# A change to a kernel

A Trainium2 kernel in raw Bass. Each change is traced through the code before it is run; then its result is given, and at the end why.

## The inputs

From the reference program:

~~~python
kernel_name = 'mk_adaln_attn_ffn_d1_seqx_r4_54a91e'
~~~

The reference program's inputs, by name, type and shape:

~~~text
x: float32 [32, 256, 256]
cond_1024: float32 [32, 256]
L0_cond_W1: float32 [256, 256]
L0_cond_b1: float32 [256]
L0_cond_W2: float32 [256, 256]
L0_cond_b2: float32 [256]
L0_attn_Wq: float32 [256, 256]
L0_attn_Wk: float32 [256, 256]
L0_attn_Wv: float32 [256, 256]
L0_attn_Wo: float32 [256, 256]
L0_cond2_base_layer: float32 [256, 256]
L0_cond2_w1: float32 [256, 256]
L0_cond2_b1: float32 [256]
L0_cond2_w2: float32 [256, 4096]
L0_cond2_b2: float32 [4096]
L0_cond2_ln_g: float32 [256]
L0_cond2_ln_b: float32 [256]
L0_ffn_ln1_weight: float32 [256]
L0_ffn_ln1_bias: float32 [256]
L0_ffn_ln2_weight: float32 [256]
L0_ffn_ln2_bias: float32 [256]
L0_ffn_qkv_weight: float32 [384, 256]
L0_ffn_proj_weight: float32 [256, 256]
L0_ffn_router_weight: float32 [256, 8]
L0_ffn_moe_w1: float32 [8, 256, 512]
L0_ffn_moe_w2: float32 [8, 512, 256]
~~~

## The kernel

This version passes the check below. Parts that the changes do not touch are left out, as marked.

~~~python
from contextlib import ExitStack
from itertools import chain
import numpy as np
import concourse.bass as bass
from concourse import mybir
F32 = mybir.dt.float32
F32R = mybir.dt.float32r
BF16 = mybir.dt.bfloat16
I32 = mybir.dt.int32
ALU = mybir.AluOpType
ACT = mybir.ActivationFunctionType
AX = mybir.AxisListType
P = 128
S, T, D = 32, 256, 256
DC = D // P
TC = T // P
RANK = 8
STACK = 3 * RANK
NH, NKV, HD = 16, 4, 16
JQ = NH // NKV
QKV = NKV * (JQ + 2) * HD
E, K, F = 8, 2, 512
FC = F // P
N = S * T
CAP = -(-N * K * 5 // (E * 4))
U1 = 2
I1 = S // U1
TG = P // S
G = T // TG
# ... lines 30 to 32 left out
BT = 512
TB = BT // P
HT = BT // 2
EARLY = 8
UNITS = (N * K + E * (HT - 1)) // HT
FULLS = 28
# ... lines 39 to 43 left out
NR = 4
PIECE = 512
PIECES = D * F // (P * PIECE)
ROW = D + 2 + E
# ... lines 48 to 52 left out
BATCHES = [(4 * m, 4) for m in range(8)]
# ... lines 54 to 62 left out
HELD = 2 * sum(n for _, n in BATCHES[EARLY_BATCH + 1:])
BATCH = 8
C_ID, C_TRI, C_CAUSAL = 0, P, 2 * P
# ... lines 66 to 69 left out
C_RESET = C_BASE + E
C_STRICT = C_RESET + E * G
# ... lines 72 to 83 left out
    order = np.zeros((P, 3, P), np.float32)
# ... lines 85 to 99 left out
    tok = np.stack([p[:, None] + np.arange(G) * P, s[:, None] * T + t[:, None] + np.arange(G) * TG], 2).astype(np.int32)
    return c, tok, order
class Chain:
    def __init__(self, eng, sem, base=0):
        self.eng, self.sem, self.base, self.n = eng, sem, base, 0
    def step(self, ins):
        ins.then_inc(self.sem, 1)
        self.n += 1
    def wait(self):
        self.eng.wait_ge(self.sem, self.base + self.n)
    def link(self, ins):
        self.step(ins)
        self.wait()
# ... lines 113 to 124 left out
    for _ in range(NEWTON):
# ... lines 126 to 135 left out
def inverse_root(nc, chain, var, tmp, seed):
    for _ in inverse_root_steps(nc, chain, var, tmp, seed):
        pass
    chain.wait()
    return tmp[:, 3 - NEWTON % 2]
# ... lines 141 to 181 left out
    filled, ends, left = (work[k][:] for k in ("filled", "ends", "left"))
# ... lines 183 to 210 left out
    full, half = slice(0, FULLS - EARLY), slice(FULLS - EARLY, n)
    filled, upto, ends, ends1, left = (work[k][:] for k in ("filled", "upto", "ends", "ends1", "left"))
# ... lines 213 to 269 left out
class Program:
    def __init__(self, nc, ctx, dram):
        self.nc, self.ctx, self.d = nc, ctx, dram
        sb = lambda name, shape, dt=F32: ctx.enter_context(nc.sbuf_tensor(name, shape, dt))
        self.cst = sb("cst", [P, C_N])
        self.ident = self.cst[:, C_ID:C_ID + P]
        self.identb = sb("identb", [P, P], BF16)
        self.identr = sb("identr", [P, P], F32R)
        self.trib = sb("trib", [P, P], BF16)
        self.causalb = sb("causalb", [P, TG, NKV, S], BF16)
        self.gate = sb("gate", [P, DC, S])
        parts = lambda name, shape: tuple(sb(f"{name}_{part}", shape, F32R) for part in ("high", "low"))
        self.Wa = parts("Wa", [P, DC, D])
        self.Wc = parts("Wc", [P, DC, D])
        self.base = sb("base", [P, DC, D])
        self.wqkv = parts("wqkv", [P, DC, QKV])
        self.wproj = sb("wproj", [P, DC, D])
        self.wroute = sb("wroute", [P, DC, E])
        self.bqkv = sb("bqkv", [P, DC + 1])
        self.ln2 = sb("ln2", [P, 2, DC])
        self.tok = sb("tok", [P, G, 2], I32)
        self.order = sb("order", [P, 3, P], BF16)
        self.strictb = sb("strictb", [P, P], BF16)
        self.onesb = sb("onesb", [P, P], BF16)
# ... lines 294 to 298 left out
        self.table = sb("table", [P, 2, NBLK], I32)
        self.owner = sb("owner", [P, NBLK, E])
        self.lower, self.upper = sb("lower", [P, NBLK]), sb("upper", [P, NBLK])
# ... lines 302 to 307 stand in the diff
        self.slots = nc.dram_tensor("slot_rows", (E * N + BT, ROW), F32, kind="Internal").ap()
    def prefetch(self, ctx):
        sb = lambda name, shape, dt=F32: ctx.enter_context(self.nc.sbuf_tensor(name, shape, dt))
        self.w1, self.w2 = [sb(f"w1e{k}", [P, PIECES, PIECE]) for k in range(2)], sb("w2e", [P, PIECES, PIECE])
# ... lines 312 to 315 left out
    def fetch_x(self, sp, m):
        i, tb = ORDER[m], SIZE[m] // P
        at = sp.value_load(self.table[0:1, 0, i:i + 1], min_val=0, max_val=E * N)
        sp.sem_inc(self.passed, 1)
        sp.dma_start(self.xr[m % NX][:, 0:tb], self.slots[bass.ds(at, SIZE[m]), :].rearrange("(t p) c -> p t c", p=P)
                     ).then_inc(self.x_in[m % NX], 16)
    def fetch_w(self, sp, m, name, dst, arrived):
        i = ORDER[m]
# ... lines 324 to 525 stand in the diff
        sem = pr.sem
        sems = lambda name: [sem(f"{name}{u}") for u in range(U1)]
        places = range(U1)
        bank = lambda name: [ctx.enter_context(nc.psum_tensor(f"{name}{u}", [P, 512], F32)) for u in places]
        pa, pb, pc, pd = (bank(n) for n in ("pa", "pb", "pc", "pd"))
        bufs = lambda name, shape, dt=F32: [sb(f"{name}{u}", shape, dt) for u in places]
        parts = lambda name, shape: [tuple(sb(f"{name}{u}_{part}", shape, F32R) for part in ("high", "low"))
# ... lines 533 to 535 left out
        stack = bufs("stack", [STACK, 2, D])
        uT = parts("uT", [P, DC, T])
        qT = parts("qT", [P, DC, T])
        vv = bufs("vv", [P, TC, D])
        pz = bufs("pz", [P, T + P])
        pT = bufs("pT", [P, T + P])
        x12 = bufs("x12_", [P, TC, 2, D])
        x1T = parts("x1T", [P, DC, T])
        layer = parts("layer", [P, DC, D])
        whole = bufs("whole", [P, DC, D])
        nrm = bufs("nrm1_", [P, TC, D])
        nT = parts("nT1_", [P, DC, T])
        nmax, den, rden = (sb(n, [P, U1, TC]) for n in ("nmax", "den", "rden"))
        stats = sb("stats1", [P, U1, TC, 6])
        mv = sb("mv1", [P, U1, TC, 2])
        spread, rstd, half, shift = (sb(n, [P, U1, TC]) for n in ("spread1", "rstd1", "half1", "shift1"))
# ... lines 552 to 554 left out
        pe_did = {n: sem(f"pe_{n}_") for n in "layer qT nT x1T score v kv q pT x2 y".split()}
        dve_did = {n: sem(f"dve_{n}_") for n in "x1 layer qT nT x1T max rden u kv st mv shift".split()}
        act_did = {n: sem(f"act_{n}_") for n in "layer qT nT x1T exp v uh q pT x2 nrm".split()}
# ... lines 558 to 571 stand in the diff
                        after(sp, pe_did["layer"], k - 1, u)
                        sp.dma_start(stack[u][:], pr.stacks[seq(k, u)]).then_inc(stack_in[u], 16)
                if has(k - 1):
                    for u in places:
                        after(sp, dve_did["x1"], k - 1, u)
                        sp.dma_start(dst[seq(k - 1, u), 0], x12[u][:, :, 0, :]).then_inc(stored1[u], 16)
                if has(k):
                    for u in places:
                        after(sp, dve_did["x1"], k - 1, u)
                        sp.dma_start(x[u][:], src[seq(k, u)]).then_inc(x_in[u], 16)
                if has(k + 2):
                    for u in places:
                        after(sp, dve_did["u"], k + 1, u)
                        sp.dma_start(xT[u][:], d["xT"][seq(k + 2, u)]).then_inc(xT_in[u], 16)
                if has(k - 1):
# ... lines 587 to 599 stand in the diff
                return ins
            def turns(out, src):
                for c in range(DC):
# ... lines 603 to 605 left out
            def step(k, has):
                if has(k - 1):
                    for u in places:
                        pe.wait_ge(stack_in[u], 16 * k)
                        after(pe, act_did["q"], k - 3, u)
                        after(pe, dve_did["x1T"], k - 2, u)
                        for c in range(DC):
                            out = pc[u][:, c * D:(c + 1) * D]
# ... lines 614 to 619 stand in the diff
                        after(pe, act_did["v"], k - 1, u)
                        for mc in range(DC):
                            ins = product(pb[u][:, mc * T:(mc + 1) * T], T, pr.Wa, uT[u],
                                          lambda a, c: a[:, c, mc * P:(mc + 1) * P], lambda b, c: b[:, c, :])
                        ins.then_inc(pe_did["qT"], 1)
                if has(k - 2):
                    for u in places:
                        after(pe, act_did["nrm"], k - 2, u)
                        after(pe, act_did["x2"], k - 2, u)
                        turns(pd[u], lambda r, c: nrm[u][:, r, c * P:(c + 1) * P]).then_inc(pe_did["nT"], 1)
                if has(k - 1):
                    for u in places:
                        after(pe, dve_did["x1"], k - 1, u)
                        after(pe, dve_did["layer"], k - 1, u)
                        turns(pc[u], lambda r, c: x12[u][:, r, 0, c * P:(c + 1) * P]).then_inc(pe_did["x1T"], 1)
# ... lines 635 to 662 left out
                if has(k):
                    for u in places:
# ... lines 665 to 667 left out
                        ins.then_inc(pe_did["pT"], 1)
# ... lines 669 to 677 left out
                if has(k):
                    for u in places:
                        after(pe, act_did["pT"], k, u)
                        after(pe, act_did["v"], k, u)
                        t.matmul(pa[u][:, 0:D], pT[u][:, 0:P], vv[u][:, 0, :], start=True, stop=True)
                        for c in range(TC):
# ... lines 684 to 693 stand in the diff
                        after(act, dve_did["layer"], k - 1, u)
                        after(act, pe_did["x2"], k - 2, u)
                        a.copy(flat(layer[u][0]), flat(whole[u])).then_inc(act_did["layer"], 1)
                if has(k):
                    for u in places:
                        after(act, pe_did["qT"], k, u)
                        a.copy(flat(qT[u][0]), pb[u][:]).then_inc(act_did["qT"], 1)
                if has(k - 2):
                    for u in places:
                        after(act, pe_did["nT"], k - 2, u)
                        a.copy(flat(nT[u][0]), pd[u][:]).then_inc(act_did["nT"], 1)
                if has(k - 1):
                    for u in places:
                        after(act, pe_did["x1T"], k - 1, u)
                        a.copy(flat(x1T[u][0]), pc[u][:]).then_inc(act_did["x1T"], 1)
                if has(k):
                    for u in places:
                        after(act, dve_did["max"], k, u)
                        for r in range(TC):
                            cols = slice(r * P, r * P + (r + 1) * P)
# ... lines 714 to 719 left out
                if has(k + 1):
                    for u in places:
                        act.wait_ge(xT_in[u], 16 * (k + 2))
                        after(act, pe_did["v"], k, u)
                        for c in range(DC):
                            s = seq(k + 1, u)
                            ins = a.activation(uT[u][0][:, c, :], xT[u][:, c, :], ACT.Copy,
                                               scale=pr.gate[:, c, s:s + 1])
# ... lines 728 to 736 left out
                if has(k):
                    for u in places:
                        after(act, pe_did["pT"], k, u)
                        a.copy(pT[u][:], pa[u][:, 0:T + P]).then_inc(act_did["pT"], 1)
                if has(k - 1):
# ... lines 742 to 747 left out
                    for u in places:
                        after(act, dve_did["shift"], k - 1, u)
                        for c in range(TC):
# ... lines 751 to 757 stand in the diff
            g.memset(half[:], -0.5).then_inc(halved, 1)
            pool.wait_ge(halved, 1)
            def step(k, has):
                if has(k - 1):
                    for u in places:
                        after(pool, act_did["layer"], k - 1, u)
                        g.tensor_tensor(flat(layer[u][1]), flat(whole[u]), flat(layer[u][0]).bitcast(F32), ALU.subtract
                                        ).then_inc(pool_did["layer"], 1)
                    for u in places:
                        after(pool, dve_did["mv"], k - 1, u)
                        g.tensor_scalar(spread[:, u, :], mv[:, u, :, 1], LN_EPS, None, ALU.add
                                        ).then_inc(pool_did["spread"], 1)
                        after(pool, pool_did["spread"], k - 1, u)
# ... lines 771 to 780 stand in the diff
                if has(k - 1):
                    for u in places:
# ... lines 783 to 791 left out
                    for u in places:
                        after(dve, pe_did["layer"], k - 1, u)
                        after(dve, pool_did["layer"], k - 2, u)
                        v.tensor_tensor(flat(whole[u]), pc[u][:], flat(pr.base), ALU.add).then_inc(dve_did["layer"], 1)
                if has(k):
                    for u in places:
                        after(dve, act_did["qT"], k, u)
                        rest(flat(qT[u][1]), pb[u][:], flat(qT[u][0])).then_inc(dve_did["qT"], 1)
# ... lines 800 to 831 left out
                if has(k - 1):
                    for u in places:
# ... lines 834 to 841 left out
                        ins.then_inc(dve_did["mv"], 1)
                    for u in places:
                        after(dve, pool_did["rstd"], k - 1, u)
                        after(dve, dve_did["mv"], k - 1, u)
# ... lines 846 to 852 stand in the diff
        sb = lambda name, shape, dt=F32: ctx.enter_context(nc.sbuf_tensor(name, shape, dt))
        sem = pr.sem
        sems = lambda name: [sem(f"{name}{u}") for u in range(U2)]
        bank = lambda name: [ctx.enter_context(nc.psum_tensor(f"{name}{u}", [P, 512], F32)) for u in range(U2)]
        ps_s, ps_w, ps_v, ps_h = (bank(n) for n in ("gs", "gw", "gv", "gh"))
# ... lines 858 to 865 left out
        x12 = bufs("xg", [P, 2, D])
        h1 = bufs("h1", [P, D])
        res = bufs("res", [P, D])
        nT = bufs("nT", [P, DC, P])
        nmax, den = (sb(n, [P, U2, TG * NKV]) for n in ("gmax", "gden"))
        stats = sb("stats2", [P, U2, 6])
        mv = sb("mv2", [P, U2, 2])
        spread, rstd, half, shift = (sb(n, [P, U2]) for n in ("spread", "rstd", "half", "shift"))
# ... lines 874 to 885 left out
        before = sb("before", [P, E, BATCH + 1], BF16)
# ... lines 887 to 898 left out
        def pipeline(eng, step):
            for k in range(-1, I2 + DEPTH + 3):
                step(k, lambda j: 0 <= j < I2)
# ... lines 902 to 909 left out
        block = ctx.enter_context(nc.Block(no_gpsimd_drain=True))
        @block.sync
        def _(sp):
            src = pr.x12.rearrange("(g t) s k n -> g (t s) (k n)", t=TG)
            dst = pr.d["out"].rearrange("(g t) s n -> g (t s) n", t=TG)
            def load(j, u):
                sp.dma_start(x12[u][:].rearrange("p k n -> p (k n)"),
                             src[bass.ds(group(j, u), 1)].rearrange("a p n -> (a p) n")).then_inc(x_in[u], 16)
            def store(j, u):
                after(sp, pool_did["res"], j, u)
                sp.sem_inc(pr.passed, 1)
                sp.dma_start(dst[bass.ds(group(j, u), 1)].rearrange("a p n -> (a p) n"), res[u][:]
                             ).then_inc(stored[u], 16)
            for u in places:
                load(0, u)
            with sp.Fori(0, I2 - 1) as j:
                for u in places:
                    store(j, u)
                    load(j + 1, u)
            sp.wait_ge(pr.planned, 1)
            sp.wait_ge(pr.scattered[0], 16 * K * 2 * sum(n for _, n in BATCHES[:EARLY_BATCH + 1]))
            pr.fetch_x(sp, 0)
            pr.fetch_w(sp, 0, "moe_w1", pr.w1[0], pr.w1_in[0])
            pr.fetch_x(sp, 1)
            pr.fetch_w(sp, 0, "moe_w2", pr.w2, pr.w2_in)
            pr.fetch_w(sp, 1, "moe_w1", pr.w1[1], pr.w1_in[1])
            for u in places:
                store(I2 - 1, u)
            for u in places:
                sp.wait_ge(stored[u], 16 * I2)
# ... lines 940 to 950 left out
                    g.tensor_tensor(rstd[:], spread[:], half[:], ALU.pow).then_inc(pool_did["rstd"], 2)
# ... lines 952 to 1300 left out
def experts(pr):
    nc, d = pr.nc, pr.d
    with ExitStack() as ctx:
        sb = lambda name, shape, dt=F32: ctx.enter_context(nc.sbuf_tensor(name, shape, dt))
        sem = pr.sem
        ph = [ctx.enter_context(nc.psum_tensor(f"ph_{f}", [P, BT], F32)) for f in range(FC)]
        pt = [ctx.enter_context(nc.psum_tensor(f"pt_{c}", [P, BT], F32)) for c in range(DC)]
        py = [ctx.enter_context(nc.psum_tensor(f"py_{c}", [P, 2, D], F32)) for c in range(TB // 2)]
        xr, w1, w2 = pr.xr, pr.w1, pr.w2
# ... lines 1310 to 1320 left out
        order = pr.order
# ... lines 1322 to 1333 left out
        added, settled = sem("added"), sem("settled")
# ... lines 1335 to 1340 left out
        block = ctx.enter_context(nc.Block(no_gpsimd_drain=True))
        @block.sync
        def _(sp):
            def load_x(m):
                if m >= NX:
                    sp.wait_ge(turned, m - NX + 1)
                    sp.wait_ge(fixing, SETTLE * (m - NX + 1))
                if m == EARLY:
                    sp.wait_ge(tabled, 1)
                    sp.wait_ge(pr.scattered[1], 16 * K * 2 * sum(n for _, n in BATCHES[EARLY_BATCH + 1:]))
                pr.fetch_x(sp, m)
            def load_w1(m):
                if m >= 2:
                    sp.wait_ge(w1_low, (m - 1) * PIECES)
                if m == EARLY:
                    sp.wait_ge(tabled, 1)
                pr.fetch_w(sp, m, "moe_w1", pr.w1[m % 2], pr.w1_in[m % 2])
            def load_w2(m):
                sp.wait_ge(w2_low, m * PIECES)
                pr.fetch_w(sp, m, "moe_w2", pr.w2, pr.w2_in)
            load_x(AHEAD - 1)
            for m in range(NBLK):
                if m + 2 < NBLK:
                    load_w1(m + 2)
                if m + 1 < NBLK:
                    load_w2(m + 1)
                if m + AHEAD < NBLK:
                    load_x(m + AHEAD)
        @block.gpsimd
        def _(pool):
            g = nc.gpsimd
            out = d["out"].rearrange("t s n -> (t s) n")
            for j in range(LATE):
                for c in range(K):
                    g.indirect_dma_start(
                        out=pr.slots, out_offset=bass.IndirectOffsetOnAxis(ap=pr.slot[:, c, G - LATE + j:G - LATE + j + 1], axis=0),
                        in_=pr.rows[:, G - LATE + j, :], in_offset=None, bounds_check=E * N - 1, oob_is_err=False,
                    ).then_inc(pr.scattered[1], 16)
            for m in range(NBLK):
                pool.wait_ge(y_did, m + 1)
                for t in range(SIZE[m] // P):
                    g.indirect_dma_start(
                        out=out, out_offset=bass.IndirectOffsetOnAxis(ap=row[m % NR][:, t:t + 1], axis=0),
                        in_=y[m % 2][:, t, :], in_offset=None, bounds_check=N - 1, oob_is_err=False,
                        compute_op=ALU.add).then_inc(added, 16)
                pool.wait_ge(added, 16 * DONE[m + 1])
                pool.sem_inc(settled, 1)
# ... lines 1388 to 1503 left out
        def _(dve):
# ... lines 1505 to 1578 left out
            wide = [a[:].rearrange("p t n -> p (t n)") for a in py]
# ... lines 1580 to 1631 left out
                    next(plan, None)
_INS = ["x", "cond_1024", "L0_cond_W1", "L0_cond_b1", "L0_cond_W2", "L0_cond_b2", "L0_attn_Wq", "L0_attn_Wk",
        "L0_attn_Wv", "L0_attn_Wo", "L0_cond2_base_layer", "L0_cond2_w1", "L0_cond2_b1", "L0_cond2_w2",
# ... lines 1635 to 1651 stand in the diff
            experts(pr)
def kernel(**inputs):
    import concourse.bacc as bacc
    from concourse.bass_utils import run_bass_kernel_spmd
    nc = bacc.Bacc("TRN2", target_bir_lowering=False, num_devices=1)
    table, tok, order = constants()
    arrays = {name: np.ascontiguousarray(inputs[name]) for name in _INS}
# ... lines 1659 to 1664 stand in the diff
    arrays["condT"] = by_rows(arrays["cond_1024"].T)
    arrays["xT"] = np.ascontiguousarray(arrays["x"].transpose(0, 2, 1).reshape(S, DC, P, T).transpose(0, 2, 1, 3))
    proj = arrays["L0_ffn_proj_weight"].reshape(D, NKV, JQ // 2, 2, HD)
# ... lines 1668 to 1672 left out
        arrays[name] = np.ascontiguousarray(w.reshape(E, P, PIECES, PIECE))
    for name in ("L0_cond2_w2", "L0_cond2_b2"):
        a = arrays[name].reshape(-1, 2, D, RANK)
        arrays[name] = np.ascontiguousarray(a.transpose(0, 1, 3, 2).reshape(-1, 2 * D * RANK))
# ... lines 1677 to 1681 left out
    arrays = {f"in_{name}": a for name, a in arrays.items()}
    r = run_bass_kernel_spmd(nc, [arrays], core_ids=[0])
    return np.ascontiguousarray(r.results[0]["out_rows"].transpose(1, 0, 2))
~~~

## The check

Each version is built for the chip and then run in the instruction-level simulator with its race detector on. The run must end, and the outputs must be finite and agree with the reference within bounds. A version can fail by a data race, a semaphore race, a deadlock, NaN or inf, wrong values, a read of memory that it has not written, or a refusal by the build. The simulator fills memory that was never written with NaN and refuses most reads of bytes that still belong to an earlier tile.

## Change 1, to the kernel above

~~~diff
--- before.py
+++ after.py
@@ -302,6 +302,7 @@
         self.sem = lambda name: ctx.enter_context(nc.semaphore(name))
         self.passed = self.sem("passed")
         self.blanked = self.sem("blanked")
+        self.blank = sb("blank", [P, ROW])
         self.scattered = [self.sem(f"scattered{k}") for k in range(2)]
         self.x12 = nc.dram_tensor("x12_rows", (T, S, 2, D), F32, kind="Internal").ap()
         self.stacks = nc.dram_tensor("stack_rows", (S, STACK, 2, D), F32, kind="Internal").ap()
@@ -324,202 +325,7 @@
         e = sp.value_load(self.table[0:1, 1, i:i + 1], min_val=0, max_val=E - 1)
         sp.sem_inc(self.passed, 1)
         sp.dma_start(dst[:], self.d[name][bass.ds(e, 1)].rearrange("a p c n -> p (a c) n")).then_inc(arrived, 16)
-def setup(pr):
-    nc, d = pr.nc, pr.d
-    with ExitStack() as ctx:
-        sb = lambda name, shape, dt=F32: ctx.enter_context(nc.sbuf_tensor(name, shape, dt))
-        sem = pr.sem
-        ps = [ctx.enter_context(nc.psum_tensor(f"setup_ps{k}", [P, 512], F32)) for k in range(8)]
-        cond = sb("cond", [S, D])
-        condn = sb("condn", [S, D])
-        w = {k: sb(f"s_{k}", [P, DC, D]) for k in ("Wq", "Wk", "Wv", "w1")}
-        W1T, W2T, WoT = (sb(n, [P, DC, D]) for n in ("W1T", "W2T", "WoT"))
-        w2 = sb("w2", [P, DC, 2 * D * RANK])
-        vec = {k: sb(f"s_{k}", [P, DC]) for k in ("b1", "b2", "c2b1", "lng", "lnb")}
-        b2 = sb("b2", [S, 2 * D * RANK])
-        xw = sb("xw", [S, 2, RANK * D])
-        xw_high, xw_low = (sb(n, [S, 2, RANK * D], F32R) for n in ("xw_high", "xw_low"))
-        ln1 = sb("ln1", [P, 2, DC])
-        condT, aeT, z, ez, hs, h2 = (sb(n, [P, DC, S]) for n in ("condT", "aeT", "z", "ez", "hs", "h2"))
-        Wa, Wc = (sb(n, [P, DC, D]) for n in ("Wa", "Wc"))
-        wqkv = sb("wqkv", [P, DC, QKV])
-        stats = sb("stats", [S, 6])
-        mv = sb("mv", [S, 2])
-        tmp = sb("tmp", [S, 4, 1])
-        seed = sb("seed", [S, 1], I32)
-        blank = sb("blank", [P, ROW])
-        order_f = sb("order_f", [P, 3, P])
-        dve, stacked = sem("setup_dve"), sem("stacked")
-        XW = 2 * D * RANK // 512
-        XW_BANKS = (0, 1, 7, 4)
-        events = {}
-        def event(name):
-            if name not in events:
-                events[name] = sem(f"done_{name}")
-            return events[name]
-        chunked = lambda a: a.rearrange("(c p) n -> p c n", p=P)
-        block = ctx.enter_context(nc.Block(no_gpsimd_drain=True))
-        half = D * RANK
-        loads = {
-            "cond": [(cond[:], d["cond_1024"]), (pr.cst[:], d["cst"]), (condT[:], d["condT"]),
-                     (W1T[:], d["L0_cond_W1"]), (W2T[:], d["L0_cond_W2"]), (w["w1"][:], chunked(d["L0_cond2_w1"])),
-                     (vec["b1"][:], d["L0_cond_b1"]), (vec["b2"][:], d["L0_cond_b2"]),
-                     (vec["c2b1"][:], d["L0_cond2_b1"]), (vec["lng"][:], d["L0_cond2_ln_g"]),
-                     (vec["lnb"][:], d["L0_cond2_ln_b"]), (b2[:], d["L0_cond2_b2"].broadcast_to([S, 2 * D * RANK]))],
-            "left": [(w2[:, :, 0:half], chunked(d["L0_cond2_w2"])[:, :, 0:half])],
-            "right": [(w2[:, :, half:], chunked(d["L0_cond2_w2"])[:, :, half:])],
-            "attn": [(w["Wq"][:], chunked(d["L0_attn_Wq"])), (w["Wk"][:], chunked(d["L0_attn_Wk"])),
-                     (w["Wv"][:], chunked(d["L0_attn_Wv"])), (WoT[:], d["L0_attn_Wo"])],
-            "rest": [(wqkv[:], d["L0_ffn_qkv_weight"]), (pr.base[:], chunked(d["L0_cond2_base_layer"])),
-                     (ln1[:, 0, :], d["L0_ffn_ln1_weight"]), (ln1[:, 1, :], d["L0_ffn_ln1_bias"]),
-                     (pr.ln2[:, 0, :], d["L0_ffn_ln2_weight"]), (pr.ln2[:, 1, :], d["L0_ffn_ln2_bias"]),
-                     (pr.wproj[:], d["L0_ffn_proj_weight"]),
-                     (pr.wroute[:], chunked(d["L0_ffn_router_weight"])), (pr.tok[:], d["tok"]),
-                     (order_f[:], d["order"])],
-        }
-        loaded = {name: sem(f"loaded_{name}") for name in loads}
-        def wait_loads(eng, name):
-            eng.wait_ge(loaded[name], 16 * len(loads[name]))
-        @block.sync
-        def _(sp):
-            for name, pairs in loads.items():
-                for dst, src in pairs:
-                    sp.dma_start(dst, src).then_inc(loaded[name], 16)
-            sp.wait_ge(event("blank"), 1)
-            for e in range(E + 1):
-                sp.dma_start(pr.slots[e * N:e * N + BT, :].rearrange("(t p) c -> p t c", p=P),
-                             blank[:, None, :].broadcast_to([P, TB, ROW])).then_inc(pr.blanked, 16)
-            sp.wait_ge(event("xw_split"), 1)
-            for side, parts in enumerate(((xw_high, xw_high, xw_low), (xw_high, xw_low, xw_high))):
-                for k, part in enumerate(parts):
-                    sp.dma_start(pr.stacks[:, k * RANK:(k + 1) * RANK, side, :],
-                                 part[:, side, :].bitcast(F32).rearrange("b (r n) -> b r n", r=RANK)).then_inc(stacked, 16)
-            for name in loads:
-                wait_loads(sp, name)
-            sp.wait_ge(stacked, 16 * 6)
-            sp.wait_ge(pr.blanked, 16 * (E + 1))
-        @block.vector
-        def _(dve_eng):
-            ch = Chain(dve_eng, dve)
-            v = nc.vector
-            ch.step(v.memset(pr.onesb[:], 1.0))
-            v.memset(blank[:], 0.0).then_inc(event("blank"), 1)
-            wait_loads(dve_eng, "cond")
-            ch.step(v.tensor_copy(pr.identb[:], pr.ident))
-            ch.step(v.tensor_copy(pr.identr[:], pr.ident))
-            ch.step(v.tensor_copy(pr.trib[:], pr.cst[:, C_TRI:C_TRI + P]))
-            ch.step(v.tensor_copy(pr.strictb[:], pr.cst[:, C_STRICT:C_STRICT + P]))
-            ch.step(v.tensor_copy(pr.causalb[:].rearrange("p t g s -> p (t g) s"),
-                                  pr.cst[:, None, C_CAUSAL:C_CAUSAL + S].broadcast_to([P, TG * NKV, S])))
-            ch.link(v.bn_stats(stats[:], cond[:]))
-            ch.link(v.bn_aggr(mv[:], stats[:]))
-            rstd = inverse_root(nc, ch, mv[:, 1:2], tmp, seed[:])
-            v.tensor_scalar(condn[:], cond[:], mv[:, 0:1], rstd, ALU.subtract, ALU.mult).then_inc(event("condn"), 1)
-            dve_eng.wait_ge(event("ps_condnT"), 1)
-            for c in range(DC):
-                ins = (v.tensor_scalar(aeT[:, c, :], ps[1][:, c * S:(c + 1) * S], vec["lng"][:, c:c + 1],
-                                        vec["lnb"][:, c:c + 1], ALU.mult, ALU.add))
-            ins.then_inc(event("aeT"), 1)
-            dve_eng.wait_ge(event("ps_h"), 1)
-            for c in range(DC):
-                ins = (v.tensor_scalar(z[:, c, :], ps[4][:, c * S:(c + 1) * S], vec["b1"][:, c:c + 1],
-                                        None, ALU.add))
-            ins.then_inc(event("z1"), 1)
-            dve_eng.wait_ge(event("exp1"), 1)
-            ch.link(v.tensor_scalar(ez[:], ez[:], 1.0, None, ALU.add))
-            ch.link(v.reciprocal(ez[:], ez[:]))
-            v.tensor_tensor(hs[:], z[:], ez[:], ALU.mult).then_inc(event("hs"), 1)
-            dve_eng.wait_ge(event("ps_gate"), 1)
-            for c in range(DC):
-                ins = (v.tensor_scalar(z[:, c, :], ps[5][:, c * S:(c + 1) * S], vec["b2"][:, c:c + 1],
-                                        None, ALU.add))
-            ins.then_inc(event("z2"), 1)
-            dve_eng.wait_ge(event("exp2"), 1)
-            ch.link(v.tensor_scalar(ez[:], ez[:], 1.0, None, ALU.add))
-            ch.link(v.reciprocal(ez[:], ez[:]))
-            ch.step(v.tensor_scalar(pr.gate[:], ez[:], 1.0, None, ALU.add))
-            for i in range(XW):
-                dve_eng.wait_ge(event("ps_xw"), i + 1)
-                v.tensor_tensor(xw[:].rearrange("b a n -> b (a n)")[:, i * 512:(i + 1) * 512],
-                                ps[XW_BANKS[i % 4]][0:S, :], b2[:, i * 512:(i + 1) * 512], ALU.add
-                                ).then_inc(event("xw"), 1)
-            dve_eng.wait_ge(event("xw"), XW)
-            ch.link(v.tensor_copy(xw_high[:], xw[:]))
-            v.tensor_tensor(xw_low[:], xw[:], xw_high[:].bitcast(F32), ALU.subtract).then_inc(event("xw_split"), 1)
-            dve_eng.wait_ge(event("ps_Wa"), 1)
-            ch.step(v.tensor_scalar(Wa[:].rearrange("p c n -> p (c n)"), ps[2][:], D ** -0.5, None, ALU.mult))
-            dve_eng.wait_ge(event("ps_Wc"), 1)
-            ch.step(v.tensor_copy(Wc[:].rearrange("p c n -> p (c n)"), ps[3][:]))
-            wait_loads(dve_eng, "rest")
-            ch.step(v.tensor_copy(pr.order[:], order_f[:]))
-            ch.link(v.tensor_scalar(wqkv[:, :, 0:D], wqkv[:, :, 0:D], HD ** -0.5, None, ALU.mult))
-            dve_eng.sem_inc(event("wqkv"), 1)
-            for c in range(DC):
-                ch.step(v.tensor_tensor(pr.base[:, c, c * P:(c + 1) * P], pr.base[:, c, c * P:(c + 1) * P], pr.ident, ALU.add))
-            dve_eng.wait_ge(event("ps_bqkv"), 1)
-            ch.step(v.tensor_copy(pr.bqkv[:], ps[5][:, 0:2 * (DC + 1)].rearrange("p (m k) -> p m k", k=2)[:, :, 1]))
-            for c in range(DC):
-                ch.step(v.tensor_scalar(wqkv[:, c, :], wqkv[:, c, :], ln1[:, 0, c:c + 1], None, ALU.mult))
-            ch.wait()
-            split = ((Wa, pr.Wa), (Wc, pr.Wc), (wqkv, pr.wqkv))
-            for full, (high, low) in split:
-                ch.step(v.tensor_copy(high[:], full[:]))
-            ch.wait()
-            for full, (high, low) in split:
-                ch.step(v.tensor_tensor(low[:], full[:], high[:].bitcast(F32), ALU.subtract))
-            ch.wait()
-        @block.tensor
-        def _(pe):
-            t = nc.tensor
-            wait_loads(pe, "cond")
-            pe.wait_ge(event("condn"), 1)
-            for c in range(DC):
-                ins = t.transpose(ps[1][:, c * S:(c + 1) * S], condn[:, c * P:(c + 1) * P], pr.ident[0:S, 0:S])
-            ins.then_inc(event("ps_condnT"), 1)
-            def product(name, out, lhs, rhs, after=None):
-                if after:
-                    pe.wait_ge(event(after), 1)
-                width = rhs.shape[2]
-                for mc in range(DC):
-                    for kc in range(DC):
-                        ins = t.matmul(out[:, mc * width:(mc + 1) * width], lhs[:, kc, mc * P:(mc + 1) * P],
-                                       rhs[:, kc, :], start=(kc == 0), stop=(kc == DC - 1))
-                ins.then_inc(event(f"ps_{name}"), 1)
-            product("h", ps[4], W1T, condT)
-            product("h2", ps[6], w["w1"], aeT, after="aeT")
-            product("gate", ps[5], W2T, hs, after="hs")
-            pe.wait_ge(event("gelu"), 1)
-            for i in range(XW):
-                if i % (XW // 2) == 0:
-                    wait_loads(pe, ("left", "right")[i // (XW // 2)])
-                if i >= 4:
-                    pe.wait_ge(event("xw"), i - 3)
-                for ic in range(DC):
-                    ins = t.matmul(ps[XW_BANKS[i % 4]][0:S, :], h2[:, ic, :], w2[:, ic, i * 512:(i + 1) * 512],
-                                   start=(ic == 0), stop=(ic == DC - 1))
-                ins.then_inc(event("ps_xw"), 1)
-            wait_loads(pe, "attn")
-            product("Wa", ps[2], w["Wq"], w["Wk"])
-            product("Wc", ps[3], w["Wv"], WoT)
-            pe.wait_ge(event("wqkv"), 1)
-            pe.wait_ge(event("z2"), 1)
-            for m in range(DC + 1):
-                for c in range(DC):
-                    ins = t.matmul(ps[5][:, 2 * m:2 * m + 2], wqkv[:, c, m * P:(m + 1) * P], ln1[:, :, c],
-                                   start=(c == 0), stop=(c == DC - 1))
-            ins.then_inc(event("ps_bqkv"), 1)
-        @block.scalar
-        def _(act):
-            act.wait_ge(event("z1"), 1)
-            nc.scalar.activation(ez[:], z[:], ACT.Exp, scale=-1.0).then_inc(event("exp1"), 1)
-            act.wait_ge(event("z2"), 1)
-            nc.scalar.activation(ez[:], z[:], ACT.Exp, scale=-1.0).then_inc(event("exp2"), 1)
-            act.wait_ge(event("ps_h2"), 1)
-            for c in range(DC):
-                ins = nc.scalar.activation(h2[:, c, :], ps[6][:, c * S:(c + 1) * S], ACT.Gelu,
-                                           bias=vec["c2b1"][:, c:c + 1])
-            ins.then_inc(event("gelu"), 1)
-def sequences(pr):
+def opening(pr):
     nc, d = pr.nc, pr.d
     with ExitStack() as ctx:
         sb = lambda name, shape, dt=F32: ctx.enter_context(nc.sbuf_tensor(name, shape, dt))
@@ -558,14 +364,76 @@
         pool_did = {n: sem(f"pool_{n}_") for n in "spread rstd layer".split()}
         halved = sem("halved1")
         seq = lambda k, u: k + I1 * u
-        def pipeline(step):
-            for k in range(-2, I1 + 2):
+        wide = lambda a, n=D: a[:].bitcast(F32).rearrange("p c n -> p (c n)").rearrange("p (c n) -> p c n", n=n)
+        rows12 = [a[:].rearrange("p r k n -> p (r k n)") for a in x12]
+        cut = lambda a, at, n: a[:, at:at + DC * n].rearrange("p (c n) -> p c n", n=n)
+        Wq, Wk, Wv, w1 = (wide(a) for two in nT for a in two)
+        W1T, W2T, WoT = (wide(a) for a in (*x1T[0], x1T[1][0]))
+        wqkv = cut(rows12[0], 0, QKV)
+        Wa, Wc = cut(rows12[1], 0, D), cut(rows12[1], DC * D, D)
+        cond, condn = (whole[0][0:S, k, :] for k in range(2))
+        order_f = nrm[0][:].rearrange("p c n -> p (c n)")[:, 0:3 * P].rearrange("p (k n) -> p k n", k=3)
+        wide_kept = pr.kept[:].rearrange("p g n -> p (g n)")
+        HALF = D * RANK
+        w2 = wide_kept[:, 0:2 * DC * HALF].rearrange("p (c n) -> p c n", c=DC)
+        b2, xw, xw_high, xw_low = (wide_kept[0:S, 2 * (DC + k) * HALF:2 * (DC + k + 1) * HALF] for k in range(4))
+        xw_high, xw_low = xw_high.bitcast(F32R), xw_low.bitcast(F32R)
+        condT, aeT, z, ez, hs, h2 = (cut(pz[0], k * DC * S, S) for k in range(6))
+        vecs = sb("vecs", [P, 9, DC])
+        b1, gate_b2, c2b1, lng, lnb, ln1w, ln1b, ln2w, ln2b = (vecs[:, k, :] for k in range(9))
+        ln1 = vecs[:, 5:7, :]
+        small = whole[1][0:S, 0, :]
+        cond_stats, cond_mv, seed = small[:, 0:6], small[:, 8:10], small[:, 16:17].bitcast(I32)
+        tmp = small[:, 12:16].rearrange("p (k n) -> p k n", n=1)
+        ps = [*pa, *pb, *pc, *pd]
+        at_condnT, at_h, at_h2, at_gate, at_bqkv = ps[1], ps[0], ps[4], ps[0], ps[1]
+        at_Wa, at_Wc, at_xw = ps[2], ps[3], ps[4:8]
+        prepared, stacked = sem("prepared"), sem("stacked")
+        CHUNK = 512
+        XW = 2 * HALF // CHUNK
+        QUARTER = 2 * HALF // 4
+        pe_set, act_set, dve_set = sem("pe_set"), sem("act_set"), sem("dve_set")
+        xw_added, xw_low_did = sem("xw_added"), sem("xw_low_did")
+        AT = {}
+        for set_, names in ((pe_set, "h condnT h2 Wa gate_in Wc bqkv xw_in"), (act_set, "exp1 exp2 gelu xw_high"),
+                            (dve_set, "blank condn z1 aeT hs wqkv z2 gate weights wqkv_parts")):
+            for n, name in enumerate(names.split()):
+                AT[name] = set_, n + 1
+        def at(name, part=0):
+            set_, n = AT[name]
+            return set_, n + part
+        chunked = lambda a: a.rearrange("(c p) n -> p c n", p=P)
+        loads = {
+            "cond": [(cond, d["cond_1024"])],
+            "gate": [(condT, d["condT"]), (W1T, d["L0_cond_W1"]), (pr.cst[:, 0:P], d["cst"][:, 0:P]),
+                     (vecs[:], d["vecs"]), (w1, chunked(d["L0_cond2_w1"])), (W2T, d["L0_cond_W2"])],
+            "query": [(Wq, chunked(d["L0_attn_Wq"])), (Wk, chunked(d["L0_attn_Wk"]))],
+            "value": [(Wv, chunked(d["L0_attn_Wv"])), (WoT, d["L0_attn_Wo"])],
+            "bias": [(wqkv, d["L0_ffn_qkv_weight"])],
+            "added": [(b2, d["L0_cond2_b2"].broadcast_to([S, 2 * HALF]))],
+            **{f"layer{k}": [(w2[:, :, k * QUARTER:(k + 1) * QUARTER],
+                              chunked(d["L0_cond2_w2"])[:, :, k * QUARTER:(k + 1) * QUARTER])] for k in range(4)},
+            "tables": [(pr.cst[:, P:], d["cst"][:, P:])],
+            "base": [(pr.base[:], chunked(d["L0_cond2_base_layer"])), (order_f, d["order"])],
+            "rest": [(pr.wproj[:], d["L0_ffn_proj_weight"]), (pr.wroute[:], chunked(d["L0_ffn_router_weight"])),
+                     (pr.tok[:], d["tok"])],
+        }
+        loaded = {name: sem(f"loaded_{name}") for name in loads}
+        def wait_loads(eng, name):
+            eng.wait_ge(loaded[name], 16 * len(loads[name]))
+        def pipeline(step, first, last):
+            for k in range(first, last):
                 step(k, lambda j: 0 <= j < I1)
         block = ctx.enter_context(nc.Block(no_gpsimd_drain=True))
         @block.sync
         def _(sp):
             src = d["x"].rearrange("s (c p) n -> s p c n", p=P)
             dst = pr.x12.rearrange("(c p) s k n -> s k p c n", p=P)
+            def load(name):
+                for out, source in loads[name]:
+                    if name in ("gate", "query", "value") and out.shape == W1T.shape:
+                        out, source = out.bitcast(F32R), source.bitcast(F32R)
+                    sp.dma_start(out, source).then_inc(loaded[name], 16)
             def step(k, has):
                 if has(k):
                     for u in places:
@@ -587,13 +455,70 @@
                     for u in places:
                         after(sp, act_did["x2"], k - 1, u)
                         sp.dma_start(dst[seq(k - 1, u), 1], x12[u][:, :, 1, :]).then_inc(stored2[u], 16)
-            pipeline(step)
+                if 0 <= k - 3 <= E:
+                    e = k - 3
+                    sp.wait_ge(*at("blank"))
+                    sp.dma_start(pr.slots[e * N:e * N + BT, :].rearrange("(t p) c -> p t c", p=P),
+                                 pr.blank[:, None, :].broadcast_to([P, TB, ROW])).then_inc(pr.blanked, 16)
+            for name in ("cond", "gate", "query", "value", "bias"):
+                load(name)
+            pipeline(step, -2, -1)
+            for name in ("added", "layer0", "layer1", "layer2", "layer3", "tables", "base", "rest"):
+                load(name)
+            pipeline(step, -1, 0)
+            for side, parts in enumerate(((xw_high, xw_high, xw_low), (xw_high, xw_low, xw_high))):
+                sp.wait_ge(xw_low_did, XW // 2 * (side + 1))
+                for k, part in enumerate(parts):
+                    sp.dma_start(pr.stacks[:, k * RANK:(k + 1) * RANK, side, :],
+                                 part[:, side * HALF:(side + 1) * HALF].bitcast(F32).rearrange("b (r n) -> b r n", r=RANK)
+                                 ).then_inc(stacked, 16)
+            sp.wait_ge(stacked, 16 * 6)
+            pipeline(step, 0, I1 + 2)
+            for name in loads:
+                wait_loads(sp, name)
             for u in places:
                 sp.wait_ge(stored1[u], 16 * I1)
                 sp.wait_ge(stored2[u], 16 * I1)
         @block.tensor
         def _(pe):
             t = nc.tensor
+            def whole_product(out, lhs, rhs):
+                width = rhs.shape[2]
+                for mc in range(DC):
+                    for kc in range(DC):
+                        ins = t.matmul(out[:, mc * width:(mc + 1) * width], lhs[:, kc, mc * P:(mc + 1) * P],
+                                       rhs[:, kc, :], start=(kc == 0), stop=(kc == DC - 1))
+                return ins
+            wait_loads(pe, "gate")
+            whole_product(at_h, W1T, condT).then_inc(pe_set, 1)
+            pe.wait_ge(*at("condn"))
+            for c in range(DC):
+                ins = t.transpose(at_condnT[:, c * S:(c + 1) * S], condn[:, c * P:(c + 1) * P], pr.ident[0:S, 0:S])
+            ins.then_inc(pe_set, 1)
+            pe.wait_ge(*at("aeT"))
+            whole_product(at_h2, w1, aeT).then_inc(pe_set, 1)
+            wait_loads(pe, "query")
+            whole_product(at_Wa, Wq, Wk).then_inc(pe_set, 1)
+            pe.wait_ge(*at("hs"))
+            whole_product(at_gate, W2T, hs).then_inc(pe_set, 1)
+            wait_loads(pe, "value")
+            whole_product(at_Wc, Wv, WoT).then_inc(pe_set, 1)
+            pe.wait_ge(*at("wqkv"))
+            for m in range(DC + 1):
+                for c in range(DC):
+                    ins = t.matmul(at_bqkv[:, 2 * m:2 * m + 2], wqkv[:, c, m * P:(m + 1) * P], ln1[:, :, c],
+                                   start=(c == 0), stop=(c == DC - 1))
+            ins.then_inc(pe_set, 1)
+            pe.wait_ge(*at("gelu"))
+            for i in range(XW):
+                if i % (XW // 4) == 0:
+                    wait_loads(pe, f"layer{i // (XW // 4)}")
+                if i >= 4:
+                    pe.wait_ge(xw_added, i - 3)
+                for ic in range(DC):
+                    ins = t.matmul(at_xw[i % 4][0:S, :], h2[:, ic, :], w2[:, ic, i * CHUNK:(i + 1) * CHUNK],
+                                   start=(ic == 0), stop=(ic == DC - 1))
+                ins.then_inc(pe_set, 1)
             def product(out, n, lhs, rhs, at_a, at_b):
                 for kc in range(DC):
                     ins = three(nc, out, lhs, rhs, lambda a: at_a(a, kc), lambda b: at_b(b, kc), kc == 0, kc == DC - 1)
@@ -614,6 +539,10 @@
                             ins = t.matmul(out, stack[u][:, 0, c * P:(c + 1) * P].bitcast(F32R),
                                            stack[u][:, 1, :].bitcast(F32R), start=True, stop=True)
                         ins.then_inc(pe_did["layer"], 1)
+                if k == 0:
+                    pe.wait_ge(*at("weights"))
+                if k == 2:
+                    pe.wait_ge(*at("wqkv_parts"))
                 if has(k):
                     for u in places:
                         after(pe, dve_did["u"], k, u)
@@ -684,10 +613,19 @@
                             ins = t.matmul(pa[u][:, D:2 * D], pT[u][:, (c + 1) * P:(c + 2) * P], vv[u][:, c, :],
                                            start=(c == 0), stop=(c == TC - 1))
                         ins.then_inc(pe_did["y"], 1)
-            pipeline(step)
+            pipeline(step, -2, I1 + 2)
         @block.scalar
         def _(act):
             a = nc.scalar
+            act.wait_ge(*at("z1"))
+            a.activation(ez, z, ACT.Exp, scale=-1.0).then_inc(act_set, 1)
+            act.wait_ge(*at("z2"))
+            a.activation(ez, z, ACT.Exp, scale=-1.0).then_inc(act_set, 1)
+            act.wait_ge(*at("h2"))
+            for c in range(DC):
+                ins = a.activation(h2[:, c, :], at_h2[:, c * S:(c + 1) * S], ACT.Gelu, bias=c2b1[:, c:c + 1])
+            ins.then_inc(act_set, 1)
+            act.wait_ge(*at("gate"))
             def step(k, has):
                 if has(k - 1):
                     for u in places:
@@ -751,7 +689,13 @@
                             ins = a.activation(nrm[u][:, c, :], pd[u][:, c * D:(c + 1) * D], ACT.Identity,
                                                scale=rstd[:, u, c:c + 1], bias=shift[:, u, c:c + 1])
                         ins.then_inc(act_did["nrm"], 1)
-            pipeline(step)
+            pipeline(step, -2, 0)
+            for i in range(XW):
+                act.wait_ge(xw_added, i + 1)
+                cols = slice(i * CHUNK, (i + 1) * CHUNK)
+                a.copy(xw_high[:, cols], xw[:, cols]).then_inc(act_set, 1)
+            act.wait_ge(*at("weights"))
+            pipeline(step, 0, I1 + 2)
         @block.gpsimd
         def _(pool):
             g = nc.gpsimd
@@ -771,10 +715,64 @@
                         after(pool, act_did["nrm"], k - 2, u)
                         g.tensor_tensor(rstd[:, u, :], spread[:, u, :], half[:, u, :], ALU.pow
                                         ).then_inc(pool_did["rstd"], 1)
-            pipeline(step)
+            pipeline(step, -2, I1 + 2)
         @block.vector
         def _(dve):
             v = nc.vector
+            ch = Chain(dve, prepared)
+            def splits(full, parts):
+                high, low = parts
+                ch.link(v.tensor_copy(high[:], full))
+                ch.step(v.tensor_tensor(low[:], full, high[:].bitcast(F32), ALU.subtract))
+            def low_part(i):
+                cols = slice(i * CHUNK, (i + 1) * CHUNK)
+                dve.wait_ge(*at("xw_high", i))
+                v.tensor_tensor(xw_low[:, cols], xw[:, cols], xw_high[:, cols].bitcast(F32), ALU.subtract
+                                ).then_inc(xw_low_did, 1)
+            def sigmoid_rest(exp):
+                dve.wait_ge(*at(exp))
+                ch.link(v.tensor_scalar(ez, ez, 1.0, None, ALU.add))
+                ch.link(v.reciprocal(ez, ez))
+            ch.step(v.memset(pr.onesb[:], 1.0))
+            v.memset(pr.blank[:], 0.0).then_inc(dve_set, 1)
+            wait_loads(dve, "cond")
+            ch.link(v.bn_stats(cond_stats, cond))
+            ch.link(v.bn_aggr(cond_mv[:], cond_stats))
+            root = inverse_root(nc, ch, cond_mv[:, 1:2], tmp, seed)
+            v.tensor_scalar(condn, cond, cond_mv[:, 0:1], root, ALU.subtract, ALU.mult).then_inc(dve_set, 1)
+            wait_loads(dve, "gate")
+            dve.wait_ge(*at("h"))
+            for c in range(DC):
+                ins = v.tensor_scalar(z[:, c, :], at_h[:, c * S:(c + 1) * S], b1[:, c:c + 1], None, ALU.add)
+            ins.then_inc(dve_set, 1)
+            dve.wait_ge(*at("condnT"))
+            for c in range(DC):
+                ins = v.tensor_scalar(aeT[:, c, :], at_condnT[:, c * S:(c + 1) * S], lng[:, c:c + 1],
+                                      lnb[:, c:c + 1], ALU.mult, ALU.add)
+            ins.then_inc(dve_set, 1)
+            sigmoid_rest("exp1")
+            v.tensor_tensor(hs, z, ez, ALU.mult).then_inc(dve_set, 1)
+            wait_loads(dve, "bias")
+            ch.step(v.tensor_scalar(wqkv[:, :, 0:D], wqkv[:, :, 0:D], HD ** -0.5, None, ALU.mult))
+            ch.wait()
+            dve.sem_inc(dve_set, 1)
+            dve.wait_ge(*at("Wa"))
+            ch.link(v.tensor_scalar(Wa.rearrange("p c n -> p (c n)"), at_Wa[:], D ** -0.5, None, ALU.mult))
+            splits(Wa, pr.Wa)
+            dve.wait_ge(*at("gate_in"))
+            for c in range(DC):
+                ins = v.tensor_scalar(z[:, c, :], at_gate[:, c * S:(c + 1) * S], gate_b2[:, c:c + 1], None, ALU.add)
+            ins.then_inc(dve_set, 1)
+            dve.wait_ge(*at("Wc"))
+            ch.link(v.tensor_copy(Wc.rearrange("p c n -> p (c n)"), at_Wc[:]))
+            sigmoid_rest("exp2")
+            v.tensor_scalar(pr.gate[:], ez, 1.0, None, ALU.add).then_inc(dve_set, 1)
+            dve.wait_ge(*at("bqkv"))
+            ch.step(v.tensor_copy(pr.bqkv[:], at_bqkv[:, 0:2 * (DC + 1)].rearrange("p (m k) -> p m k", k=2)[:, :, 1]))
+            for c in range(DC):
+                ch.step(v.tensor_scalar(wqkv[:, c, :], wqkv[:, c, :], ln1[:, 0, c:c + 1], None, ALU.mult))
+            ch.wait()
+            dve.wait_ge(*at("gate"))
             def rest(out, full, high):
                 return v.tensor_tensor(out, full, high.bitcast(F32), ALU.subtract)
             def step(k, has):
@@ -846,7 +844,37 @@
                         after(dve, act_did["nrm"], k - 2, u)
                         v.scalar_tensor_tensor(shift[:, u, :], mv[:, u, :, 0], -1.0, rstd[:, u, :],
                                                ALU.mult, ALU.mult).then_inc(dve_did["shift"], 1)
-            pipeline(step)
+            pipeline(step, -2, 0)
+            splits(Wc, pr.Wc)
+            for i in range(XW):
+                cols = slice(i * CHUNK, (i + 1) * CHUNK)
+                if i == 0:
+                    wait_loads(dve, "added")
+                dve.wait_ge(*at("xw_in", i))
+                v.tensor_tensor(xw[:, cols], at_xw[i % 4][0:S, :], b2[:, cols], ALU.add).then_inc(xw_added, 1)
+                if i > 0:
+                    low_part(i - 1)
+            low_part(XW - 1)
+            wait_loads(dve, "tables")
+            ch.step(v.tensor_copy(pr.trib[:], pr.cst[:, C_TRI:C_TRI + P]))
+            ch.step(v.tensor_copy(pr.identb[:], pr.ident))
+            ch.wait()
+            dve.sem_inc(dve_set, 1)
+            splits(wqkv, pr.wqkv)
+            ch.wait()
+            dve.sem_inc(dve_set, 1)
+            pipeline(step, 0, 1)
+            wait_loads(dve, "base")
+            for c in range(DC):
+                ch.step(v.tensor_tensor(pr.base[:, c, c * P:(c + 1) * P], pr.base[:, c, c * P:(c + 1) * P], pr.ident, ALU.add))
+            ch.step(v.tensor_copy(pr.order[:], order_f))
+            ch.step(v.tensor_copy(pr.identr[:], pr.ident))
+            ch.step(v.tensor_copy(pr.strictb[:], pr.cst[:, C_STRICT:C_STRICT + P]))
+            ch.step(v.tensor_copy(pr.causalb[:].rearrange("p t g s -> p (t g) s"),
+                                  pr.cst[:, None, C_CAUSAL:C_CAUSAL + S].broadcast_to([P, TG * NKV, S])))
+            ch.step(v.tensor_copy(pr.ln2[:], vecs[:, 7:9, :]))
+            ch.wait()
+            pipeline(step, 1, I1 + 2)
 def positions(pr):
     nc, d = pr.nc, pr.d
     with ExitStack() as ctx:
@@ -1635,17 +1663,19 @@
         "L0_cond2_b2", "L0_cond2_ln_g", "L0_cond2_ln_b", "L0_ffn_ln1_weight", "L0_ffn_ln1_bias",
         "L0_ffn_ln2_weight", "L0_ffn_ln2_bias", "L0_ffn_qkv_weight", "L0_ffn_proj_weight",
         "L0_ffn_router_weight", "L0_ffn_moe_w1", "L0_ffn_moe_w2"]
+VECS = ["L0_cond_b1", "L0_cond_b2", "L0_cond2_b1", "L0_cond2_ln_g", "L0_cond2_ln_b", "L0_ffn_ln1_weight",
+        "L0_ffn_ln1_bias", "L0_ffn_ln2_weight", "L0_ffn_ln2_bias"]
 def program(nc, dram):
     with ExitStack() as ctx:
         pr = Program(nc, ctx, dram)
-        setup(pr)
         with ExitStack() as ahead, ExitStack() as inner:
             kept = inner.enter_context(nc.sbuf_tensor("kept", [P, G, (DC + 1) * P], F32, side="right"))
+            pr.kept = kept
             pr.q = kept[:, :, 0:DC * P].rearrange("p g (c t s) -> p c g t s", c=DC, t=TG)
             pr.kv = kept[:, :, DC * P:].rearrange("p g (t s) -> p g t s", t=TG)
             pr.rows = kept[:, :, 0:ROW]
             pr.logits = inner.enter_context(nc.sbuf_tensor("logits", [P, G, E], F32, side="right"))
-            sequences(pr)
+            opening(pr)
             pr.prefetch(ahead)
             positions(pr)
             inner.close()
@@ -1659,6 +1689,7 @@
     for name, a in arrays.items():
         if a.shape == (D,):
             arrays[name] = np.ascontiguousarray(a.reshape(DC, P).transpose(1, 0))
+    arrays["vecs"] = np.ascontiguousarray(np.stack([arrays.pop(name) for name in VECS], 1))
     by_rows = lambda a: np.ascontiguousarray(a.reshape(DC, P, -1).transpose(1, 0, 2))
     for name in ("L0_cond_W1", "L0_cond_W2", "L0_attn_Wo"):
         arrays[name] = by_rows(arrays[name].T)
~~~

### Trace

1. The hunks in order.
 - `Program` gains `blank` [P, 266].
 - `setup` is removed and `sequences` becomes `opening`.
 - Setup buffers become views of `nT`, `x1T`, `x12`, `whole`, `nrm`, `pz` and `pr.kept`. `vecs` and 20 semaphores are new, and `ps` lists pa0, pa1, pb0, pb1, pc0, pc1, pd0, pd1.
 - SP gets grouped loads, some bitcast to F32R, split pipeline ranges, stack stores and blank stores at k = 3..11.
 - PE gets setup products and waits at k = 0 and 2. ACT gets exps, gelu and high parts. Pool only gets a range.
 - DVE gets setup arithmetic around ranges (-2,0), (0,1) and (1,18).
 - The host packs nine vectors. `program` sets `pr.kept` and drops `setup`.

2. Do the views fit?
 - `kept` has G = 64 times 384 = 24576 floats. `w2` takes 2*2*2048 = 8192, then four views of 4096 end at 24576 exactly.
 - `x12` has 1024 floats: `wqkv` takes 768, and `Wa` with `Wc` take 1024. `pz[0]` has 384, which is six cuts of 64. `nrm[0]` has 512 against 384.
 - `small` uses columns 0:6, 8:10, 12:16 and 16:17, all disjoint.
 - Four `nT` parts and three `x1T` parts match the seven names. Setup's buffers vanish, so growth is only about 1.1 KiB.

3. Do the `AT` numbers match issue order?
 - PE increments h 1, condnT 2, h2 3, Wa 4, gate_in 5, Wc 6, bqkv 7, then xw_in 8..15.
 - ACT gives exp1 1, exp2 2, gelu 3, xw_high 4..11.
 - DVE gives blank 1, condn 2, z1 3, aeT 4, hs 5, wqkv 6, z2 7, gate 8, weights 9, wqkv_parts 10.
 - All agree with the lists. The three bare `dve.sem_inc` calls are sequencer operations. Each follows `ch.wait()` on a later DVE instruction, so it cannot pass earlier work on that FIFO engine.

4. Is there a cycle in the opening?
 - DVE z1 needs PE h. PE condnT needs condn, issued before z1. h2 needs aeT, and gate_in needs hs, whose exp1 needs only z1. z2 needs gate_in, exp2 needs z2, gelu follows exp2 on ACT and needs h2.
 - PE bqkv needs wqkv, which DVE issues before its wait for Wa. PE xw needs gelu, which waits on no later PE product.
 - No edge returns.

5. Banks.
 - `at_gate` reuses `at_h` (ps[0]). PE waits for `hs`, issued after DVE read `at_h` for z1.
 - `at_bqkv` reuses ps[1]. PE has waited for `aeT`, which read it.
 - xw chunk 0 reuses ps[4] after `at("gelu")`, whose ACT instructions read ps[4].
 - xw chunk 4 waits `xw_added` 1, the add that read ps[4], and chunk 7 waits 4.
 - PE step 0 waits for `weights` before its first product into pb. DVE has read Wa and Wc from pb, and all eight adds are complete by then. This closes.

6. Same-engine reads on DVE. The Trainium skill's VectorE page warns that the drain does not make a same-engine read after write safe.
 - `Wa` is linked, its high part is linked, then the low part is issued. `Wc` is the same.
 - `ez` uses two links. `z` is read for hs only after exp1, which itself waited on z1.
 - `wqkv` is scaled, then `ch.wait()`. The ln1 scaling follows later with another `ch.wait()` before the split.
 - `xw` is read by `low_part` after ACT's copy, which waited on `xw_added`. Closed.

7. Steps -2 and -1 run before most weights exist. Do they touch views?
 - SP loads `xT`. ACT writes `uT[0]` high from `pr.gate`, after `act.wait_ge(*at("gate"))`. DVE forms the low part after its own wait for gate. Neither `uT` nor `xT` is aliased.
 - SP at k = -1 waits for dve u 0 after having loaded xT 0 at k = -2, and gate depends only on loads already issued. No deadlock.

8. The xw chunks: XW = 8 and QUARTER = 1024.
 - PE waits for layer0 at i = 0, layer1 at 2 and layer3 at 6, each two chunks wide.
 - ACT copies chunk i after `xw_added` i+1. DVE low i waits xw_high i. DVE adds i+1 before low i, needing PE i+1. For i+1 = 4 PE needs `xw_added` 1, already issued.
 - SP waits `xw_low_did` 4 then 8: columns 0:2048 are chunks 0..3 and the rest chunks 4..7. The six stores complete at `stacked` 96 before any stack load. Closed.

9. When are aliased bytes overwritten?
 - `pz[0]` is written by the main ACT range, after `weights`. PE's reads of `h2` are finished because the DVE adds waited on them.
 - `x12[0]` holds `wqkv` until `splits(wqkv, pr.wqkv)`, waited before DVE range (0,1), and x1 is first made at k = 1, in range (1,18). Matmuls reading `wqkv` ended at bqkv.
 - `x1T` is first written at k = 1 and `nT` at k = 2, after PE transposes that follow the setup products in PE order.
 - `nrm[0]` holds `order_f`. ACT writes nrm 0 after DVE shift 0 in range (1,18), and the order copy precedes that with `ch.wait()`.
 - `kept` receives q and kv from later stages. PE layer at k = 1 waits for a stack load issued after `stacked`, so the stores out of `kept` have ended.

10. Late constants.
 - `pr.base` is added to `ident` before range (1,18), and the layer add uses it at k = 1.
 - `identr` is also written there. If `turns` uses it, the first x1T turn waits `after(pe, dve_did["layer"], k - 1, u)`, and layer 0 is made after that `ch.wait()`. Its use at k = 0 would lie in lines left out.
 - PE waits for wqkv_parts at k = 2. The qkv projection is left out, but it needs normalised rows, which first reach `nT` at k = 2.

11. `pr.blanked` is no longer waited at the block end. The stores are e = 0..8 at k = 3..11 and `pr.blank` persists, so the source bytes are safe. Whether the scatter waits for 144 lies in `positions`, left out. No fault follows from printed lines.

12. Host data. `VECS` order equals the unpacking order, and the stack of [P, DC] arrays on axis 1 gives [P, 9, 2]. `ln1` is rows 5:7 and `pr.ln2` rows 7:9. Correct.

13. Operand legality: `out, source = out.bitcast(F32R), source.bitcast(F32R)` then `sp.dma_start(out, source)`. W1T, w1, W2T, Wq, Wk, Wv and WoT have shape [128, 2, 256] and take this path.
 - Does it cast? Both sides carry the same 4-byte dtype and no value is to change. Yet the Trainium skill's DMA page says a float32r source is read as float32, so a float32r destination counts as a cast, a SWDGE-only feature enforced at build time.
 - These seven are exactly the loads whose buffers are declared F32R, and the matmuls read them back as F32. No printed line shows the builder's test, so this place stays open and is the main risk for H.

14. Weighing. Counts, banks, aliases and waits close on the printed lines. The riskiest new overwrite is DVE's x1 into `x12[0]` over `wqkv`, closed by `splits(wqkv, pr.wqkv)` and `ch.wait()` before `pipeline(step, 0, 1)`. The float32r load on SP could be refused, and the blank wait is unseen. With equal dtypes on both sides, passing is somewhat likelier than refusal.

Verdict before the run: it passes the check (chance of passing: 64 in 100).

### Result

The version was refused by the build.

~~~text
ValueError: only gpsimd can initiate dmas that cast (dtypes that differ, or float32r to float32r), but attempted to cast in_=AP(tensor=DRamTensorHandle(name='in_L0_cond_W1', shape=VecI64([128, 2, 256]), dtype=dt.float32r, base_partition=0, manual_sbuf_range=None, manual_base_name=None, donated_from=None), offset=0, ap=[[512, 128], [256, 2], [1, 256]], const_val=None, runtime_checks=(), dep_tracking_offset=None) to out=AP(tensor=SBTensorHandle(name='x1T0_high', shape=VecI64([128, 2, 256]), dtype=dt.float32r, base_partition=0, manual_sbuf_range=None, manual_base_name=None, donated_from=None), offset=0, ap=[[512, 128], [256, 2], [1, 256]], const_val=None, runtime_checks=(), dep_tracking_offset=None)
  line 1678, in program: opening(pr)
  line 428, in opening: @block.sync
  line 464, in _: load(name)
  line 436, in load: sp.dma_start(out, source).then_inc(loaded[name], 16)
~~~

## Trying a fix

Step 13 found this fault. The message names `in_L0_cond_W1` going to `x1T0_high`, both float32r, issued by `sp.dma_start(out, source)`. The two bitcast lines cause it for all seven weight loads, so plain F32 is needed on both sides.

~~~diff
--- before.py
+++ after.py
@@ -432,6 +432,4 @@
             def load(name):
                 for out, source in loads[name]:
-                    if name in ("gate", "query", "value") and out.shape == W1T.shape:
-                        out, source = out.bitcast(F32R), source.bitcast(F32R)
                     sp.dma_start(out, source).then_inc(loaded[name], 16)
             def step(k, has):
~~~

`wide` already views the F32R buffers as F32, and the sources are F32, so SP issues plain copies of the same bytes. The risk is a build rule on F32 writes into buffers that F32R matmuls read later; `stack`, loaded as F32 and read through a bitcast, passed in the version before. The other risks are a late constant or the missing end wait on `pr.blanked`, which left-out lines decide. A pass is likelier. Chance of passing: 75 in 100.

The patched version was refused by the build.

~~~text
DOES NOT COMPILE: [INTERNAL_ERROR] [NCC_INLA001] Unhandled exception with message: === BIR verification failed ===
Reason: Instruction output is consumed by FP32r matmult I-706 but is not rounded to FP32r
Instruction: I-54
Opcode: DMACopy
Instruction Source: (DMACopy: I-54)Source Kernel "kernel:"File "kernel.py",line 434
Output index: 0
Argument AP:
Access Pattern: [[512,128],[1,512]]
Offset: 0
Memory Location: {x1T0_high}@SB<0,95680>(128x2048)#Internal DebugInfo: <x1T0_high||[128, 2, 256]>
[cut]
~~~

### A second try, on top of the first

The refused float32r copy is gone; the first patch fell short, because a rule behind it now shows. DMACopy I-54 writes `x1T0_high` as F32, while FP32r matmult I-706 reads that location, and the verifier wants every such output rounded. All seven weights lie in `nT` or `x1T` parts, so each would meet it. SP may not write F32R and F32 is not accepted there, so the weights need F32 buffers. `whole[0]`, `whole[1]`, `vv[0]`, `vv[1]` and `nrm[1]` hold 512 floats each, and take five. Wq and Wv go into the halves of `x12[1]`, where `Wa` and `Wc` replace them after `at("Wa")` and `at("Wc")`. `cond` and `small` move to `pz[1]` (256 + 128 = 384), `condn` to columns 768:1024 of `x12[0]`.

~~~diff
--- before.py
+++ after.py
@@ -365,12 +365,11 @@
         halved = sem("halved1")
         seq = lambda k, u: k + I1 * u
-        wide = lambda a, n=D: a[:].bitcast(F32).rearrange("p c n -> p (c n)").rearrange("p (c n) -> p c n", n=n)
         rows12 = [a[:].rearrange("p r k n -> p (r k n)") for a in x12]
         cut = lambda a, at, n: a[:, at:at + DC * n].rearrange("p (c n) -> p c n", n=n)
-        Wq, Wk, Wv, w1 = (wide(a) for two in nT for a in two)
-        W1T, W2T, WoT = (wide(a) for a in (*x1T[0], x1T[1][0]))
+        Wk, w1, W1T, W2T, WoT = (a[:] for a in (whole[0], whole[1], vv[0], vv[1], nrm[1]))
         wqkv = cut(rows12[0], 0, QKV)
         Wa, Wc = cut(rows12[1], 0, D), cut(rows12[1], DC * D, D)
-        cond, condn = (whole[0][0:S, k, :] for k in range(2))
+        Wq, Wv = Wa, Wc
+        cond, condn = pz[1][0:S, 0:D], rows12[0][0:S, DC * QKV:DC * QKV + D]
         order_f = nrm[0][:].rearrange("p c n -> p (c n)")[:, 0:3 * P].rearrange("p (k n) -> p k n", k=3)
         wide_kept = pr.kept[:].rearrange("p g n -> p (g n)")
@@ -383,5 +382,5 @@
         b1, gate_b2, c2b1, lng, lnb, ln1w, ln1b, ln2w, ln2b = (vecs[:, k, :] for k in range(9))
         ln1 = vecs[:, 5:7, :]
-        small = whole[1][0:S, 0, :]
+        small = pz[1][0:S, D:D + P]
         cond_stats, cond_mv, seed = small[:, 0:6], small[:, 8:10], small[:, 16:17].bitcast(I32)
         tmp = small[:, 12:16].rearrange("p (k n) -> p k n", n=1)
~~~

No printed DMA then writes a buffer declared F32R, and no space is added. The new overwrites stay ordered: `vv` and `pz` are written by main steps that follow `weights`, `whole` and `nrm[1]` from k = 1, and `Wa` and `Wc` only after PE has read Wq and Wv. The risk is another rounding refusal, for `kept` or for an F32R read in left-out lines, or a late constant or `blanked` race that no run has reached yet. Chance of passing: 73 in 100.

The patched version passed the check.

The pass confirms that SP may issue the seven loads as plain F32 copies into F32 buffers, and that the shared places hold for this check; no chip ran it. It cures both refusals and adds no wait. Only the choice of buffers changes, and `Wa` and `Wc` replace their inputs. No run tested a move alone, and the order claimed for `vv` and `pz` rests partly on left-out lines. The second try's sentence that the verifier wants every such output rounded is too wide: `stack`, declared F32, is also filled by a DMA as F32 and read by matmuls through a bitcast to F32R, and it was never refused.

## Why change 1 failed

Two build rules decide the case. The Trainium skill's DMA page gives the first: a float32r destination always casts, whatever the source, and a cast may be issued only from gpsimd. Dropping the bitcasts satisfies it.

The run of the first try then showed the second. The build's verifier refused `x1T0_high`, a buffer declared F32R that an FP32r matmult reads, because a DMA writes it as F32, not rounded to FP32r. The message does not say why `stack` escapes this test: its buffer is declared F32, but it is also filled from `pr.stacks`, an Internal DRAM tensor, and not from a kernel input. The matmults that read `x1T` belong to the main pipeline, not to the setup products, yet the refusal came although the loaded weight is dead by then. With those buffers SP was caught between the rules: an F32R write is a cast, and an F32 write is not rounded.

Before the change `setup` loaded the weights into F32 buffers of their own, such as `W1T` and `s_Wq`, so neither rule was met. Placing them in F32 buffers restores that.

On a chip. The build refuses this version, so no program exists and nothing reaches a chip.

The trace in hindsight. Step 13 found the line, named the seven loads and cited the deciding sentence, then left it undecided: "No printed line shows the builder's test, so this place stays open". The sentence it had just cited leaves no room: the destination is float32r, the limit is enforced at build time, and `@block.sync` makes the issuer SP. No builder line was needed.

Step 14 then weighed "With equal dtypes on both sides, passing is somewhat likelier than refusal". That assumed equal dtypes exempt the copy, which the rule's "always" denies. The forecast should have been a refusal by the build.

Step 13 also noted that these buffers are declared F32R, but looked only at the setup matmuls, which read them as F32. The first try kept the same buffers: plain F32 copies into them met the rounding rule, a risk it had named, and its comparison with `stack`, filled from the Internal tensor `pr.stacks`, did not carry over. The patched version needed both the plain copies and other buffers.

Step 3 is badly put: each bare `dve.sem_inc` follows a `ch.wait()` on an instruction issued before it, after which earlier DVE work is complete. The counts hold on recount: 20 new semaphores, seven bitcast loads, XW = 8, and `kept` ending at 24576.

To carry over. When a DMA's destination is float32r, by a bitcast or by its declaration, check the issuing queue: such a copy counts as a cast though the dtypes match, and from SP or ACT the build refuses it. Before dropping the bitcast, check who else reads the buffer: a plain F32 load into one that FP32r matmults read can be refused as not rounded.
